# A change to a kernel

A Trainium2 kernel in raw Bass. Each change is traced through the code before it is run; then its result is given, and at the end why.

## The inputs

The reference program's inputs, by name, type and shape:

~~~text
L0_attn_a_hidden_states: float32 [2, 512, 512]
L0_attn_a_q_codes: int32 [512, 4096]
L0_attn_a_q_scales: float32 [4, 4096]
L0_attn_a_k_codes: int32 [512, 1024]
L0_attn_a_k_scales: float32 [4, 1024]
L0_attn_a_v_codes: int32 [512, 1024]
L0_attn_a_v_scales: float32 [4, 1024]
L0_attn_a_o_codes: int32 [4096, 512]
L0_attn_a_o_scales: float32 [32, 512]
L0_attn_b_Wq: float32 [512, 512]
L0_attn_b_Wk: float32 [512, 128]
L0_attn_b_Wv: float32 [512, 128]
L0_attn_b_Wo: float32 [512, 512]
L0_ffn_gate_w: float32 [8, 512]
L0_ffn_lora_A: float32 [8, 64, 512]
L0_ffn_lora_B: float32 [8, 512, 64]
~~~

## The kernel

This version passes the check below. Parts that the changes do not touch are left out, as marked.

~~~python
from contextlib import ExitStack
import numpy as np
import concourse.bass as bass
from concourse import mybir
F32 = mybir.dt.float32
F16 = mybir.dt.float16
BF16 = mybir.dt.bfloat16
I32 = mybir.dt.int32
U32 = mybir.dt.uint32
ALU = mybir.AluOpType
ACT = mybir.ActivationFunctionType
AX = mybir.AxisListType.X
P = 128
B, S, D = 2, 512, 512
TOK = B * S
NT = TOK // P
ST = S // P
KT = D // P
EPS = 1e-5
A_HEADS, KV_HEADS, A_HD = 32, 8, 128
# ... lines 21 to 27 stand in the diff
PROJ_DN_B = 2.0 ** -15
P_UP = 2.0 ** 15
MASKED = -1e30
S_OFF = [0, P, 3 * P, 6 * P]
TRI = 10 * P
S_BANK = [(0, 0), (1, 0), (0, P), (2, 0)]
# ... lines 34 to 36 left out
O_BANK = [6, 6, 6, 0, 1, 2, 6, 0]
# ... lines 38 to 41 left out
ROT_AT = [i for i, (n, _) in enumerate(PROJ) if n != "v"]
HEAD = 4
MID = {0: 4, 1: 5, 2: 7, 3: 9, 4: 10, 5: 11}
LATE = {1: 6, 2: 8}
# ... lines 46 to 51 stand in the diff
QUANT = ("q", "k", "v", "o")
QUANT_COLS = {"q": P, "k": P // 4, "v": P // 4, "o": P}
def T_BANK(unit):
    return (2, 7)[unit % 2]
def build(nc, t_in, out):
    ctx = ExitStack()
    with ctx:
        def sb(name, shape, dt):
            return ctx.enter_context(nc.sbuf_tensor(name, shape, dt))
        def sem(name):
            return ctx.enter_context(nc.semaphore(name))
        bank = [ctx.enter_context(nc.psum_tensor(f"bank{i}", [P, 512], F32)) for i in range(8)]
        x = sb("x", [P, NT, D], F32)
        xt_hi = sb("xt_hi", [P, KT, TOK], F16)
        xt_lo = sb("xt_lo", [P, KT, TOK], F16)
        xn = sb("xn", [P, 2, D], F32)
        ident = sb("ident", [P, P], F32)
# ... lines 69 to 74 left out
        iota_e = sb("iota_e", [P, EXPERTS], F32)
# ... lines 76 to 90 left out
        c_out_b = sb("c_out_b", [P, 1], F32)
        c_ffn = sb("c_ffn", [P, 1], F32)
        c_gate = sb("c_gate", [P, 1], F32)
# ... lines 94 to 99 left out
        def sa(name, shape, dt):
            return a_ctx.enter_context(nc.sbuf_tensor(name, shape, dt))
# ... lines 102 to 111 left out
        kvscale = sa("kvscale", [P, 2, KT, P], F32)
# ... lines 113 to 115 left out
        wq_hi = sa("wq_hi", [P, KT, 512], F16)
        wq_lo = sa("wq_lo", [P, KT, 512], F16)
        wkv_hi = sa("wkv_hi", [P, 2, KT, P], F16)
        wkv_lo = sa("wkv_lo", [P, 2, KT, P], F16)
# ... lines 120 to 137 left out
        a_ctx.close()
        qt_b = sb("qt_b", [P, B_HEADS // 2, TOK], F16)
        kt_b = sb("kt_b", [P, KV_HEADS, 2, TOK], F16)
        bv_hi = sb("bv_hi", [P, NT, KV_HEADS * B_HD], F16)
        bv_lo = sb("bv_lo", [P, NT, KV_HEADS * B_HD], F16)
        ctx_b = sb("ctx_b", [P, NT, D], F32)
# ... lines 144 to 161 stand in the diff
        rq1 = staged("rq1", [P, 2, D], F32)
        rq2 = staged("rq2", [P, 2, D], F32)
        rk1 = staged("rk1", [P, 2, P], F32)
        rk2 = staged("rk2", [P, 2, P], F32)
        q_stack = staged("q_stack", [P, 2, B_HEADS * B_ST], F16)
        k_stack = staged("k_stack", [P, 2, KV_HEADS * B_ST], F16)
        stage.close()
# ... lines 169 to 171 left out
        d_const, d_x, d_scale, d_raw, d_scr, d_out = (sem(n) for n in (
            "d_const", "d_x", "d_scale", "d_raw", "d_scr", "d_out"))
        consts, chain, amaxq_done, amaxw_done, redq, redw, invq_done, invw_done, scn_done, whi_done, wlo_done = (
            sem(n) for n in ("consts", "chain", "amaxq_done", "amaxw_done", "redq", "redw", "invq_done",
                             "invw_done", "scn_done", "whi_done", "wlo_done"))
        ln_stat, ln_rstd, xn_ready, xt_ps, xthi_done, xt_done = (sem(n) for n in (
            "ln_stat", "ln_rstd", "xn_ready", "xt_ps", "xthi_done", "xt_done"))
        d_q, d_kv, d_o = sem("d_q"), sem("d_kv"), sem("d_o")
        wfull_done = sem("wfull_done")
        whi, w32_done, q_code, kv_code, o_code = (sem(n) for n in ("whi", "w32_done", "q_code", "kv_code", "o_code"))
        q_w, kv_w, o_w = sem("q_w"), sem("kv_w"), sem("o_w")
        proj_ps, proj_read, rot_ready, rothi_done, rot_done, vhi_done = (sem(n) for n in (
            "proj_ps", "proj_read", "rot_ready", "rothi_done", "rot_done", "vhi_done"))
        s_ps, smax_done, shift_done, exp_done, rden_done, prob_done = (sem(n) for n in (
# ... lines 186 to 194 stand in the diff
        zeros_done, bt_ps, bt_act, bt_dve = (sem(n) for n in ("zeros_done", "bt_ps", "bt_act", "bt_dve"))
        bs_ps, bsmax, bshift, bexp, brden, bpt_ps, bpthi, bpt, bctx_ps, bctx = (sem(n) for n in (
            "bs_ps", "bsmax", "bshift", "bexp", "brden", "bpt_ps", "bpthi", "bpt", "bctx_ps", "bctx"))
        block = ctx.enter_context(nc.Block())
        N_CONST = 6
        @block.sync
        def _(sp):
# ... lines 202 to 210 left out
            for dst, src in ((ident, "ident"), (mask_f, "mask"), (cos_a, "cos_a"), (sin_a, "sin_a"),
                             (cos_b, "cos_b"), (sin_b, "sin_b")):
                sp.dma_start(dst[:], t_in[src]).then_inc(d_const, 16)
# ... lines 214 to 249 left out
            for t in range(NT):
                sp.wait_ge(y_added, NT + B * ST + t + 1)
# ... lines 252 to 254 left out
        def _(pool):
# ... lines 256 to 266 left out
            def dequant(n, code, scale, hi, lo):
                pool.tensor_tensor(hi, code, scale, ALU.mult).then_inc(whi, 1)
                pool.tensor_tensor(code, code, scale, ALU.mult).then_inc(w32_done, 1)
# ... lines 270 to 282 left out
            def rope_add(j, u, idx):
                pool.wait_ge(proj_read, 12 * j + idx + 1)
                pool.tensor_tensor(rt1[:, u % 2], rt1[:, u % 2], rt2[:, u % 2], ALU.add).then_inc(rot_ready, 1)
            def rope_lo(j, u, dst, src):
                pool.wait_ge(rothi_done, 10 * j + u + 1)
                pool.tensor_tensor(dst, rt1[:, u % 2], src, ALU.subtract).then_inc(rot_done, 1)
            rot_dst = [(k_lo[:, i], k_hi[:, i]) if n == "k" else (q_lo[:, i], q_hi[:, i])
                       for n, i in PROJ if n != "v"]
            def group(j, last):
                n0 = 10 * j + 6
                o_piece = {3: 0, 4: 1, 6: 2, 7: 3}
                for u in range(10):
# ... lines 295 to 302 left out
                    if u >= 8 and not last:
                        deq_kv(j + 1, u - 8, n0 + u - 4)
                if not last:
                    for g in range(KT):
# ... lines 307 to 309 left out
            for g in range(KT):
                deq_q(0, g, 2 + g)
            pool.wait_ge(amaxw_done, len(WEIGHTS))
            pool.partition_all_reduce(pow_w[:, 0:len(WEIGHTS)], amax_w[:, 0:len(WEIGHTS)], P,
                                      bass.bass_isa.ReduceOp.max).then_inc(redw, 1)
# ... lines 315 to 323 stand in the diff
                i2 = t % 2
                pool.wait_ge(bq_mul, t + 1)
                pool.tensor_tensor(rq1[:, i2], rq1[:, i2], rq2[:, i2], ALU.add).then_inc(bq_rot, 1)
                pool.wait_ge(bk_mul, t + 1)
                pool.tensor_tensor(rk1[:, i2], rk1[:, i2], rk2[:, i2], ALU.add).then_inc(bk_rot, 1)
                pool.wait_ge(bq_hi, t + 1)
                st = q_stack[:, i2].rearrange("p (h e a d) -> p h e a d", h=B_HEADS, e=2, a=2)
                rq = rq1[:, i2].rearrange("p (h d) -> p h d", d=B_HD).unsqueeze(2)
                pool.tensor_tensor(st[:, :, :, 1], rq.broadcast_to([P, B_HEADS, 2, B_HD]), st[:, :, :, 0],
# ... lines 333 to 338 stand in the diff
                act.wait_ge(xt_ps, NT * c + t + 1)
                act.activation(xt_hi[:, :, t * P:(t + 1) * P], bank[3 + t % 2][:].rearrange("p (k n) -> p k n", k=KT),
                               ACT.Copy, scale=X_UP).then_inc(xthi_done, 1)
            def codes(j, code, code_f, loaded, count, done):
                act.wait_ge(loaded, count)
                act.activation(code_f[:].rearrange("p a b -> p (a b)") if len(code_f.shape) == 3 else
                               code_f[:].rearrange("p i a b -> p (i a b)"),
                               code[:].rearrange("p a b -> p (a b)") if len(code.shape) == 3 else
                               code[:].rearrange("p i a b -> p (i a b)"), ACT.Copy, bias=-8.0).then_inc(done, 1)
            for t in range(NT):
                ln_hi(0, t)
# ... lines 350 to 353 left out
            for i, n in enumerate(WEIGHTS):
                act.activation(w_hi[n][:], raw[n], ACT.Copy, scale=inv_w[:, i:i + 1]).then_inc(whi_done, 1)
            rot_hi = [k_hi[:, i] if n == "k" else q_hi[:, i] for n, i in PROJ if n != "v"]
            def rope_hi(j, u):
                act.wait_ge(rot_ready, 10 * j + u + 1)
                act.activation(rot_hi[u], rt1[:, u % 2], ACT.Copy).then_inc(rothi_done, 1)
            def v_high(j, b):
                act.wait_ge(proj_ps, 12 * j + V_AT[b] + 1)
                act.activation(v_hi[:, b], bank[PROJ_BANK[V_AT[b]]][:], ACT.Copy, scale=PROJ_DN).then_inc(vhi_done, 1)
            def exps(n, i2, score, ready, done):
                for i in S_ORDER:
                    bk, o = S_BANK[i]
                    w = (i + 1) * P
                    c = S_PLACE[i]
                    if i != 2:
                        act.wait_ge(ready, 3 * n + bk + 1)
                    act.activation(prob[:, i2, S_OFF[i]:S_OFF[i] + w], bank[bk][:, o:o + w], ACT.Exp,
                                   bias=shift[:, i2, c:c + 1], scale=score[:, 0:1],
                                   accum_out=rsum[:, i2, c:c + 1]).then_inc(done, 1)
            def pt_high(base, piece, ps, done, scale, pt):
                w = S if piece < 2 else 2 * P
                act.wait_ge(ps, base + piece + 1)
                act.activation(pt[:, piece * S:piece * S + w], bank[PT_BANK[piece]][:, 0:w], ACT.Copy,
                               scale=scale).then_inc(done, 1)
            def ctx_high(j, s):
                act.wait_ge(ctx_ps, 8 * j + s + 1)
                act.activation(ctx_hi[:, s], bank[5][:], ACT.Copy, scale=1.0 / P_UP).then_inc(ctxhi_done, 1)
# ... lines 381 to 385 left out
            def group(j, last):
# ... lines 387 to 389 left out
                for s in range(8):
# ... lines 391 to 402 left out
                    if s == 3 and not last:
                        codes(j, kvcode, kvcode_f, d_kv, 64 * (j + 1) + 64, kv_code)
                    if s == 4 and not last:
# ... lines 406 to 409 left out
            act.wait_ge(wlo_done, len(WEIGHTS))
            with act.Fori(0, KV_HEADS - 1) as j:
                group(j, False)
# ... lines 413 to 430 stand in the diff
                act.wait_ge(bq_rot, t + 1)
                st = q_stack[:, i2].rearrange("p (h e a d) -> p h e a d", h=B_HEADS, e=2, a=2)
                rq = rq1[:, i2].rearrange("p (h d) -> p h d", d=B_HD).unsqueeze(2)
                act.activation(st[:, :, :, 0], rq.broadcast_to([P, B_HEADS, 2, B_HD]), ACT.Copy).then_inc(bq_hi, 1)
                act.wait_ge(bk_rot, t + 1)
                st = k_stack[:, i2].rearrange("p (h e a d) -> p h e a d", h=KV_HEADS, e=2, a=2)
                rk = rk1[:, i2].rearrange("p (h d) -> p h d", d=B_HD).unsqueeze(2)
# ... lines 438 to 450 stand in the diff
                h = P // 2
                kt = kt_b[:].rearrange("p (c e) f n -> p c e f n", e=2)
                for e in range(2):
                    for f in range(2):
                        last = act.activation(
# ... lines 456 to 467 stand in the diff
                    if not (first and s == 0):
                        for piece in range(3):
                            pt_high(3 * n - 3, piece, bpt_ps, bpthi, P_UP, ptb_hi[:, (s - 1) % 2])
                    exps(n, s % 2, c_score_b, bshift, bexp)
            b_group(0, True)
            with act.Fori(1, KV_HEADS) as j:
                b_group(j, False)
            for piece in range(3):
                pt_high(3 * (8 * KV_HEADS - 1), piece, bpt_ps, bpthi, P_UP, ptb_hi[:, 1])
            for t in range(NT):
                m_high(NT + t, 1.0 / P_UP)
            experts(1)
        @block.tensor
        def _(pe):
            def three(out_ap, a_hi, a_lo, b_hi, b_lo, k, n, stop=True):
                pe.matmul(out_ap, a_hi, b_hi, start=(k == 0), stop=False)
                pe.matmul(out_ap, a_hi, b_lo, start=False, stop=False)
                return pe.matmul(out_ap, a_lo, b_hi, start=False, stop=(stop and k == n - 1))
            def ln_t(c, t):
                i = NT * c + t
                pe.wait_ge(xn_ready, i + 1)
                if i >= 2:
                    pe.wait_ge(xt_done, i - 1)
                for k in range(KT):
                    mm = pe.transpose(bank[3 + t % 2][:, k * P:(k + 1) * P], xn[:, t % 2, k * P:(k + 1) * P], ident[:])
                mm.then_inc(xt_ps, 1)
            pe.wait_ge(d_const, 16 * N_CONST)
            for t in range(NT):
                ln_t(0, t)
            pe.wait_ge(chain, 3)
            pe.wait_ge(xt_done, NT)
            def project(j, idx):
# ... lines 500 to 512 left out
                if kind == "v":
                    for t in range(ST):
                        c0 = (b * ST + t) * P
                        for g in range(KT):
                            mm = three(o_ap[:, t * P:(t + 1) * P], xt_hi[:, g, c0:c0 + P], xt_lo[:, g, c0:c0 + P],
                                       wkv_hi[:, 1, g], wkv_lo[:, 1, g], g, KT)
                else:
                    for g in range(KT):
# ... lines 521 to 523 left out
                        mm = three(o_ap[:], a_hi, a_lo, xt_hi[:, g, cols], xt_lo[:, g, cols], g, KT)
                mm.then_inc(proj_ps, 1)
            def scores(j, s):
                b = s // GROUP
                pe.wait_ge(rot_done, 10 * j + ROT_AT.index(PROJ.index(("q", s))) + 1)
                for i in S_ORDER:
                    bk, o = S_BANK[i]
                    w = (i + 1) * P
                    if i != 2 and s:
                        pe.wait_ge(exp_done, 4 * (8 * j + s - 1) + bk + 2)
# ... lines 534 to 538 left out
                    mm = pe.matmul(bank[bk][:, o + w - P:o + w], ident_b[:], mask_b[:], start=False, stop=True)
                    if i != 0:
                        mm.then_inc(s_ps, 1)
            def transposes(n, piece, ready, need, ps, bk, i2):
                if piece == 0:
                    pe.wait_ge(ready, need)
                for k, tiles in enumerate([(0,), (1, 3), (2,)][piece]):
                    for i in range(tiles, ST):
                        o = T_OFF[tiles] - piece * S + (i - tiles) * P
                        mm = pe.transpose(bank[bk][:, o:o + P],
                                          prob[:, i2, S_OFF[i] + tiles * P:S_OFF[i] + (tiles + 1) * P], ident[:])
                mm.then_inc(ps, 1)
# ... lines 551 to 557 left out
            def a_pv(j, s):
# ... lines 559 to 563 left out
                for kt in (0, 1, 3, 2):
# ... lines 565 to 572 left out
                    mm = pe.matmul(o_ap, v_lo[:, b, vs], pt_hi[:, tc], start=False, stop=(kt == 2))
                mm.then_inc(ctx_ps, 1)
            def a_out(j, t):
# ... lines 576 to 585 left out
                ts = slice((t % ST) * P, (t % ST + 1) * P)
                for hh in range(GROUP):
                    if t == ST and hh == GROUP - 1:
                        pe.wait_ge(ctx_done, 8 * j + 8)
                    mm = three(bank[O_BANK[t]][:], ctx_hi[:, b * GROUP + hh, ts], ctx_lo[:, b * GROUP + hh, ts],
                               wo_hi[:, hh], wo_lo[:, hh], hh, GROUP)
                mm.then_inc(o_ps, 1)
            with pe.Fori(0, KV_HEADS) as j:
# ... lines 594 to 608 left out
                        a_out(j, O_LATE[s])
                a_transposes(j, 7)
                a_out(j, 3)
# ... lines 612 to 632 stand in the diff
                ts = slice(t * P, (t + 1) * P)
                for k in range(KT):
                    mm = three(out_ap, xt_hi[:, k, ts], xt_lo[:, k, ts], wh[:, k], wl[:, k], k, KT)
# ... lines 636 to 657 stand in the diff
                    bk = bank[T_BANK(5 * t + w)]
                    if w == 0:
                        pe.wait_ge(bq_lo, t + 1)
# ... lines 661 to 669 left out
                        pe.wait_ge(bt_dve, 2 * t + 1)
                    for c in range(4):
                        src = (q_stack[:, t % 2, (4 * w + c) * P:(4 * w + c + 1) * P] if w < 4 else
# ... lines 673 to 680 stand in the diff
                wide(bank[t % 2][:], t, "b_q", D).then_inc(bq_ps, 1)
                if t >= 2:
                    pe.wait_ge(bv_lo_done, t - 1)
                wide(bank[5 + t % 2][:, 0:2 * P], t, "b_kv", 2 * P).then_inc(bkv_ps, 1)
# ... lines 685 to 690 left out
            def b_scores(j, s, first):
                hh, b = s // B, s % B
                n = 8 * j + s
                for i in S_ORDER:
                    bk, o = S_BANK[i]
                    w = (i + 1) * P
                    if i != 2 and not (first and s == 0):
                        pe.wait_ge(bexp, 4 * n - 4 + bk + 2)
                    pe.matmul(bank[bk][:, o:o + w],
# ... lines 700 to 703 left out
                    mm = pe.matmul(bank[bk][:, o + w - P:o + w], ident_b[:], mask_b[:], start=False, stop=True)
                    if i != 0:
                        mm.then_inc(bs_ps, 1)
            def b_transposes(n, i2, first):
                for piece in range(3):
                    if not first:
                        pe.wait_ge(bpt, 3 * n - 3 + piece + 1)
                    transposes(n, piece, bexp, 4 * n + 4, bpt_ps, PT_BANK[piece], i2)
            def b_pv(j, s, first):
                b = s % B
                n = 8 * j + s
                if not first:
                    pe.wait_ge(bctx, n)
# ... lines 717 to 719 left out
                for i in range(ST):
                    o_ap = bank[5][:, i * B_HD:(i + 1) * B_HD]
                    for kt in range(i + 1):
                        tc = slice(T_OFF[kt] + (i - kt) * P, T_OFF[kt] + (i - kt + 1) * P)
                        vh, vl = bv_hi[:, b * ST + kt, vc], bv_lo[:, b * ST + kt, vc]
                        mm = three(o_ap, hi[:, tc], lo[:, tc], vh, vl, kt, i + 1)
                mm.then_inc(bctx_ps, 1)
# ... lines 727 to 735 left out
            b_group(0, True)
            with pe.Fori(1, KV_HEADS) as j:
                b_group(j, False)
# ... lines 739 to 747 stand in the diff
            off = 0
            dve.wait_ge(d_scale, 64)
            for i, n in enumerate(QUANT):
# ... lines 751 to 754 left out
            def power_of_two(value, inv, n, red, done):
# ... lines 756 to 758 left out
                dve.tensor_single_scalar(value[:, 0:n].bitcast(U32), value[:, 0:n].bitcast(U32), 0x7F800000,
                                         ALU.bitwise_and).then_inc(red, 1)
                dve.wait_ge(red, 3)
                dve.reciprocal(inv[:, 0:n], value[:, 0:n]).then_inc(red, 1)
                dve.wait_ge(red, 4)
                dve.tensor_scalar(inv[:, 0:n], inv[:, 0:n], W_UP, None, ALU.mult).then_inc(done, 1)
                dve.wait_ge(done, 1)
            def ln_stats(c, t):
                i = 3 * (NT * c + t)
                dve.bn_stats(bn[:, t], x[:, t]).then_inc(ln_stat, 1)
                dve.wait_ge(ln_stat, i + 1)
                dve.bn_aggr(mv[:, t], bn[:, t]).then_inc(ln_stat, 1)
                dve.wait_ge(ln_stat, i + 2)
                dve.tensor_scalar(mv[:, t, 1:2], mv[:, t, 1:2], EPS, None, ALU.add).then_inc(ln_stat, 1)
            def ln_norm(c, t):
                i = NT * c + t
                if i >= 2:
                    dve.wait_ge(xt_ps, i - 1)
                dve.wait_ge(ln_rstd, i + 1)
                dve.tensor_scalar(xn[:, t % 2], x[:, t], mv[:, t, 0:1], rstd[:, t:t + 1], ALU.subtract,
                                  ALU.mult).then_inc(xn_ready, 1)
            def ln_lo(c, t):
                dve.wait_ge(xthi_done, NT * c + t + 1)
                dve.scalar_tensor_tensor(out=xt_lo[:, :, t * P:(t + 1) * P],
                                         in0=bank[3 + t % 2][:].rearrange("p (k n) -> p k n", k=KT), scalar=X_UP,
                                         in1=xt_hi[:, :, t * P:(t + 1) * P], op0=ALU.mult,
                                         op1=ALU.subtract).then_inc(xt_done, 1)
            power_of_two(pow_q, inv_q, 4, redq, invq_done)
            off = 0
            for i, n in enumerate(QUANT):
                w = QUANT_COLS[n]
                dve.tensor_scalar(scn[:, off:off + w], scn[:, off:off + w], inv_q[:, i:i + 1], None,
                                  ALU.mult).then_inc(scn_done, 1)
# ... lines 792 to 796 left out
            dve.tensor_copy(ident_h[:], ident[:]).then_inc(chain, 1)
            dve.tensor_copy(ident_b[:], ident[:]).then_inc(chain, 1)
# ... lines 799 to 804 left out
            dve.tensor_tensor(c_score[:, 0:1], pow_q[:, 0:1], pow_q[:, 1:2], ALU.mult).then_inc(chain, 1)
            dve.tensor_tensor(c_out[:], pow_q[:, 2:3], pow_q[:, 3:4], ALU.mult).then_inc(chain, 1)
            dve.wait_ge(chain, 5)
            k_a = float(A_HD ** -0.5) / 16.0
            dve.tensor_scalar(c_score[:, 1:2], c_score[:, 0:1], -k_a, None, ALU.mult).then_inc(chain, 1)
            dve.tensor_scalar(c_out[:], c_out[:], 1.0 / (4.0 * W_UP), None, ALU.mult).then_inc(chain, 1)
            dve.wait_ge(chain, 7)
            dve.tensor_scalar(c_score[:, 0:1], c_score[:, 0:1], k_a, None, ALU.mult).then_inc(chain, 1)
# ... lines 813 to 817 left out
            for i, n in enumerate(WEIGHTS):
                dve.wait_ge(whi_done, i + 1)
                dve.scalar_tensor_tensor(out=w_lo[n][:], in0=raw[n], scalar=inv_w[:, i:i + 1], in1=w_hi[n][:],
                                         op0=ALU.mult, op1=ALU.subtract).then_inc(wlo_done, 1)
            p_a, p_b, p_q, p_kv, p_o, p_g = (pow_w[:, i:i + 1] for i in range(6))
            k_b = float(B_HD ** -0.5) / 1024.0
            dve.tensor_tensor(c_ffn[:], p_a, p_b, ALU.mult).then_inc(chain, 1)
            dve.tensor_tensor(c_score_b[:, 0:1], p_q, p_kv, ALU.mult).then_inc(chain, 1)
            dve.tensor_tensor(c_out_b[:], p_kv, p_o, ALU.mult).then_inc(chain, 1)
            dve.tensor_scalar(c_gate[:], p_g, 1.0 / (X_UP * W_UP), None, ALU.mult).then_inc(chain, 1)
            dve.wait_ge(chain, 12)
            dve.tensor_scalar(c_ffn[:], c_ffn[:], 1.0 / (32.0 * W_UP), None, ALU.mult).then_inc(chain, 1)
            dve.tensor_scalar(c_out_b[:], c_out_b[:], 1.0 / (32.0 * W_UP), None, ALU.mult).then_inc(chain, 1)
            dve.tensor_scalar(c_score_b[:, 1:2], c_score_b[:, 0:1], -k_b, None, ALU.mult).then_inc(chain, 1)
            dve.wait_ge(chain, 15)
            dve.tensor_scalar(c_score_b[:, 0:1], c_score_b[:, 0:1], k_b, None, ALU.mult).then_inc(chain, 1)
            dve.wait_ge(chain, 16)
            def rope(j, u, idx):
# ... lines 836 to 842 left out
                dve.tensor_tensor(rt1[:, u % 2], ps[:], cos_a[:], ALU.mult).then_inc(proj_read, 1)
            def v_low(j, b):
                dve.wait_ge(vhi_done, 2 * j + b + 1)
                dve.scalar_tensor_tensor(out=v_lo[:, b], in0=bank[PROJ_BANK[V_AT[b]]][:], scalar=PROJ_DN,
                                         in1=v_hi[:, b], op0=ALU.mult, op1=ALU.subtract).then_inc(proj_read, 1)
            def row_max(n, i2, ps, own, done, score):
                for bk, places in enumerate(((0, 1), (2,), (3,))):
                    dve.wait_ge(ps, 3 * n + bk + 1)
# ... lines 851 to 857 left out
                    dve.tensor_scalar(shift[:, i2, c0:c1], smax[:, i2, c0:c1], score[:, 1:2], None,
                                      ALU.mult).then_inc(done, 1)
            def pt_low(base, piece, hi_done, done, scale, hi, lo):
# ... lines 861 to 863 left out
                dve.scalar_tensor_tensor(out=lo[:, c], in0=bank[PT_BANK[piece]][:, 0:w], scalar=scale, in1=hi[:, c],
                                         op0=ALU.mult, op1=ALU.subtract).then_inc(done, 1)
            def normalise(j, s):
                n = 8 * j + s
                dve.wait_ge(exp_done, 4 * n + 4)
                dve.reciprocal(rden[:, s % 2], rsum[:, s % 2]).then_inc(rden_done, 1)
                dve.wait_ge(rden_done, n + 1)
                for i in range(ST):
# ... lines 872 to 874 left out
                    dve.tensor_scalar(pr, pr, rden[:, s % 2, c:c + 1], P_UP, ALU.mult, ALU.mult).then_inc(prob_done, 1)
            def ctx_low(j, s):
                dve.wait_ge(ctxhi_done, 8 * j + s + 1)
                dve.scalar_tensor_tensor(out=ctx_lo[:, s], in0=bank[5][:], scalar=1.0 / P_UP, in1=ctx_hi[:, s],
                                         op0=ALU.mult, op1=ALU.subtract).then_inc(ctx_done, 1)
            def o_add(j, t):
                dve.wait_ge(o_ps, NT * j + t + 1)
                dve.scalar_tensor_tensor(out=x[:, t], in0=bank[O_BANK[t]][:], scalar=c_out[:, 0:1], in1=x[:, t],
                                         op0=ALU.mult, op1=ALU.add).then_inc(o_added, 1)
# ... lines 884 to 888 left out
            with dve.Fori(0, KV_HEADS) as j:
# ... lines 890 to 907 left out
                for piece in range(3):
                    pt_low(24 * j + 21, piece, pthi_done, pt_done, 1.0, pt_hi, pt_lo)
                o_add(j, 3)
# ... lines 911 to 975 stand in the diff
            def rope_products(src, o1, o2, t):
                heads = src.shape[1] // B_HD
                cs = cos_b[:, t % ST].unsqueeze(1)
                s4 = src.rearrange("p (h a d) -> p h a d", a=2, d=H2)
                v2 = o2.rearrange("p (h a d) -> p h a d", a=2, d=H2)
                for a in range(2):
                    sn = sin_b[:, t % ST, a].unsqueeze(1)
                    dve.tensor_tensor(v2[:, :, a], s4[:, :, 1 - a], sn.broadcast_to([P, heads, H2]), ALU.mult)
                return dve.tensor_tensor(o1.rearrange("p (h d) -> p h d", d=H2), src.rearrange("p (h d) -> p h d", d=H2),
                                         cs.broadcast_to([P, 2 * heads, H2]), ALU.mult)
            def kv_low(t):
                dve.wait_ge(bk_hi, t + 1)
                st = k_stack[:, t % 2].rearrange("p (h e a d) -> p h e a d", h=KV_HEADS, e=2, a=2)
                rk = rk1[:, t % 2].rearrange("p (h d) -> p h d", d=B_HD).unsqueeze(2)
                dve.tensor_tensor(st[:, :, 1], rk.broadcast_to([P, KV_HEADS, 2, B_HD]), st[:, :, 0],
                                  ALU.subtract).then_inc(bk_lo, 1)
                dve.wait_ge(bv_hi_done, t + 1)
                dve.scalar_tensor_tensor(out=bv_lo[:, t], in0=bank[5 + t % 2][:, P:2 * P], scalar=PROJ_DN_B,
                                         in1=bv_hi[:, t], op0=ALU.mult, op1=ALU.subtract).then_inc(bv_lo_done, 1)
            def stack_out(t):
                for w in range(2, 4):
                    dve.wait_ge(bt_ps, 5 * t + w + 1)
# ... lines 998 to 1007 stand in the diff
                if t >= 2:
                    dve.wait_ge(bq_lo, t - 1)
                rope_products(bank[t % 2][:], rq1[:, t % 2], rq2[:, t % 2], t).then_inc(bq_mul, 1)
                dve.wait_ge(bkv_ps, t + 1)
                rope_products(bank[5 + t % 2][:, 0:P], rk1[:, t % 2], rk2[:, t % 2], t).then_inc(bk_mul, 1)
                if t:
                    stack_out(t - 1)
            kv_low(NT - 1)
            stack_out(NT - 1)
            def b_ctx(j, s):
# ... lines 1018 to 1020 left out
                dve.tensor_tensor(ctx_b[:, b * ST:(b + 1) * ST, bass.ds(j * (GROUP * B_HD) + hh * B_HD, B_HD)
                                        ].rearrange("p (u v) d -> p u v d", u=2),
                                  bank[5][:, 0:ST * B_HD].rearrange("p (u v d) -> p u v d", u=2, v=2),
                                  rden[:, s % 2].rearrange("p (v u) -> p u v", u=2).unsqueeze(3)
                                  .broadcast_to([P, 2, 2, B_HD]), ALU.mult).then_inc(bctx, 1)
            def b_low(n, i2):
                for piece in range(3):
                    pt_low(3 * n, piece, bpthi, bpt, P_UP, ptb_hi[:, i2], ptb_lo[:, i2])
            def b_group(j, first):
                for s in range(8):
# ... lines 1031 to 1038 left out
                    if not (first and s < 2):
                        dve.wait_ge(bctx, n - 1)
                    dve.wait_ge(bexp, 4 * n + 4)
                    dve.reciprocal(rden[:, s % 2], rsum[:, s % 2]).then_inc(brden, 1)
                    dve.wait_ge(brden, n + 1)
            b_group(0, True)
            with dve.Fori(1, KV_HEADS) as j:
                b_group(j, False)
# ... lines 1047 to 1056 stand in the diff
    inv = (np.float32(1.0) / np.float32(10000.0) ** (np.arange(0, A_HD, 2, dtype=np.float32) / np.float32(A_HD)))
    f = pos[:, None] * inv.astype(np.float32)[None, :]
    cos, sin = np.cos(f).T.astype(np.float32), np.sin(f).T.astype(np.float32)
    cos_a = np.concatenate([cos, cos]) * np.float32(PROJ_DN)
    sin_a = np.concatenate([sin, -sin]) * np.float32(PROJ_DN)
    theta, factor, hi, lo, ctx_len = 500000.0, 32.0, 4.0, 1.0, 1024
    idx = np.arange(0, B_HD, 2, dtype=np.float32) / np.float32(B_HD)
    freq = np.float32(1.0 / (2.0 * np.pi)) * (np.float32(theta) ** (-idx)).astype(np.float32)
    scaled = np.where(freq < lo / ctx_len, freq / np.float32(factor), freq)
    smooth = np.clip((ctx_len * freq - np.float32(lo)) / np.float32(hi - lo), 0.0, 1.0).astype(np.float32)
    mid = (1 - smooth) * (freq / np.float32(factor)) + smooth * freq
    freq = np.where((freq >= lo / ctx_len) & (freq <= hi / ctx_len), mid, scaled).astype(np.float32)
    phase = (np.float32(2.0 * np.pi) * pos)[:, None] * freq[None, :]
    table = lambda a: np.ascontiguousarray(
        (a.astype(np.float32) * np.float32(PROJ_DN_B)).reshape(ST, P, -1).transpose(1, 0, 2))
# ... lines 1072 to 1074 left out
    return {"ident": np.eye(P, dtype=np.float32), "mask": mask, "cos_a": cos_a.astype(np.float32),
            "sin_a": sin_a.astype(np.float32), "cos_b": table(np.cos(phase)), "sin_b": sin_b}
def kernel(**inputs):
# ... lines 1078 to 1081 left out
    tiles = lambda w: w.reshape(KT, P, -1).transpose(1, 0, 2).reshape(P, -1)
    def even_odd(w, heads):
        return w.reshape(-1, heads, A_HD // 2, 2).swapaxes(2, 3).reshape(w.shape)
    def by_group(w):
        return w.reshape(KT, P, KV_HEADS, -1).transpose(2, 1, 0, 3)
    def scales_by_group(w):
        return w.reshape(KT, KV_HEADS, -1).transpose(1, 0, 2).reshape(-1)
    q, k = even_odd(a[pre + "q_codes"], A_HEADS), even_odd(a[pre + "k_codes"], KV_HEADS)
    qs, ks = even_odd(a[pre + "q_scales"], A_HEADS), even_odd(a[pre + "k_scales"], KV_HEADS)
    lora_a, lora_b = a["L0_ffn_lora_A"], a["L0_ffn_lora_B"]
# ... lines 1092 to 1098 left out
        "lora_b": tiles(lora_b.transpose(0, 2, 1).reshape(EXPERTS * RANK, D)),
        "b_q": tiles(a["L0_attn_b_Wq"]), "b_o": tiles(a["L0_attn_b_Wo"]),
        "b_kv": tiles(np.concatenate([a["L0_attn_b_Wk"], a["L0_attn_b_Wv"]], axis=1)),
        "gate": tiles(a["L0_ffn_gate_w"].T),
# ... lines 1103 to 1112 left out
~~~

## The check

Each version is built for the chip and then run in the instruction-level simulator with its race detector on. The run must end, and the outputs must be finite and agree with the reference within bounds. A version can fail by a data race, a semaphore race, a deadlock, NaN or inf, wrong values, a read of memory that it has not written, or a refusal by the build. The simulator fills memory that was never written with NaN and refuses most reads of bytes that still belong to an earlier tile.

## Change 1, to the kernel above

~~~diff
--- before.py
+++ after.py
@@ -21,7 +21,7 @@
 GROUP = A_HEADS // KV_HEADS
 B_HEADS, B_HD = 32, 16
 B_ST = 4 * B_HD
-EXPERTS, RANK = 8, 64
+EXPERTS, RANK, TOP_K = 8, 64, 2
 X_UP = 2.0 ** 10
 W_UP = 2.0 ** 10
 PROJ_DN = 2.0 ** -18
@@ -46,6 +46,9 @@
 O_MID = {6: 1, 7: 2}
 O_LATE = {5: 0}
 T_OFF = {0: 0, 1: S, 3: S + 3 * P, 2: 2 * S}
+HALF = NT // 2
+GATE_BANK = [5, 7]
+MT_BANK = [2, 0]
 WEIGHTS = ("lora_a", "lora_b", "b_q", "b_kv", "b_o", "gate")
 W_COLS = {"lora_a": KT * EXPERTS * RANK, "lora_b": KT * D, "b_q": KT * D, "b_kv": KT * 2 * KV_HEADS * B_HD,
           "b_o": KT * D, "gate": KT * EXPERTS}
@@ -144,18 +147,20 @@
         hs = sb("hs", [P, 2, D], F32)
         mt_hi = sb("mt_hi", [P, 2, D], F16)
         mt_lo = sb("mt_lo", [P, 2, D], F16)
-        lg = sb("lg", [P, 2, 8], F32)
-        top = sb("top", [P, 2, 8], F32)
-        topi = sb("topi", [P, 2, 8], U32)
-        topf = sb("topf", [P, 2, 8], F32)
-        dif = sb("dif", [P, 2, 2], F32)
-        ex = sb("ex", [P, 2, 2], F32)
-        exs = sb("exs", [P, 2, 1], F32)
-        exr = sb("exr", [P, 2, 1], F32)
-        wgt = sb("wgt", [P, 2, 2], F32)
-        oh0 = sb("oh0", [P, 2, 8], F32)
-        oh1 = sb("oh1", [P, 2, 8], F32)
-        wfull = sb("wfull", [P, 2, 8], F32)
+        lg = sb("lg", [P, NT, EXPERTS], F32)
+        top = sb("top", [P, NT, 8], F32)
+        topi = sb("topi", [P, NT, 8], U32)
+        topf = sb("topf", [P, NT, TOP_K], F32)
+        dif = sb("dif", [P, NT, TOP_K], F32)
+        ex = sb("ex", [P, NT, TOP_K], F32)
+        exs = sb("exs", [P, NT, 1], F32)
+        exr = sb("exr", [P, NT, 1], F32)
+        wgt = sb("wgt", [P, NT, TOP_K], F32)
+        chosen = sb("chosen", [P, NT, TOP_K, EXPERTS], F32)
+        wfull = sb("wfull", [P, NT, EXPERTS], F32)
+        hidden_ = ExitStack()
+        hidden = hidden_.enter_context(nc.sbuf_tensor("hidden", [P, NT, EXPERTS * RANK], F32))
+        hidden_.close()
         stage = ExitStack()
         def staged(name, shape, dt):
             return stage.enter_context(nc.sbuf_tensor(name, shape, dt))
@@ -186,9 +191,9 @@
             "s_ps", "smax_done", "shift_done", "exp_done", "rden_done", "prob_done"))
         pt_ps, pthi_done, pt_done, ctx_ps, ctxhi_done, ctx_done, o_ps, o_added = (sem(n) for n in (
             "pt_ps", "pthi_done", "pt_done", "ctx_ps", "ctxhi_done", "ctx_done", "o_ps", "o_added"))
-        g_ps, lg_done, dif_done, ex_done, gch, h_ps, hs_done, mt_ps, mthi_done, mt_done, y_ps, y_added = (
-            sem(n) for n in ("g_ps", "lg_done", "dif_done", "ex_done", "gch", "h_ps", "hs_done", "mt_ps",
-                             "mthi_done", "mt_done", "y_ps", "y_added"))
+        g_ps, dif_done, ex_done, gate_step, h_ps, h_done, hs_done, mt_ps, mthi_done, mt_done, y_ps, y_added = (
+            sem(n) for n in ("g_ps", "dif_done", "ex_done", "gate_step", "h_ps", "h_done", "hs_done",
+                             "mt_ps", "mthi_done", "mt_done", "y_ps", "y_added"))
         bq_ps, bkv_ps, bq_mul, bk_mul, bq_rot, bk_rot, bq_hi, bk_hi, bv_hi_done, bq_lo, bk_lo, bv_lo_done = (
             sem(n) for n in ("bq_ps", "bkv_ps", "bq_mul", "bk_mul", "bq_rot", "bk_rot", "bq_hi", "bk_hi",
                              "bv_hi_done", "bq_lo", "bk_lo", "bv_lo_done"))
@@ -315,9 +320,21 @@
             with pool.Fori(0, KV_HEADS - 1) as j:
                 group(j, False)
             group(KV_HEADS - 1, True)
+            def weighted(ph):
+                for t in range(NT):
+                    if t % HALF == 0:
+                        pool.wait_ge(wfull_done, 2 * ph + t // HALF + 1)
+                    pool.wait_ge(h_done, NT * ph + t + 1)
+                    if t >= 2:
+                        pool.wait_ge(mt_ps, 2 * NT * ph + t - 1)
+                    pool.tensor_tensor(hs[:, t % 2].rearrange("p (e r) -> p e r", e=EXPERTS),
+                                       hidden[:, t].rearrange("p (e r) -> p e r", e=EXPERTS),
+                                       wfull[:, t].unsqueeze(2).broadcast_to([P, EXPERTS, RANK]),
+                                       ALU.mult).then_inc(hs_done, 1)
             for t in range(NT):
                 ln_rsqrt(1, t)
             pool.memset(kt_b[:], 0.0).then_inc(zeros_done, 1)
+            weighted(0)
             for t in range(NT):
                 ln_rsqrt(2, t)
             for t in range(NT):
@@ -333,6 +350,7 @@
                                    ALU.subtract).then_inc(bq_lo, 1)
             for t in range(NT):
                 ln_rsqrt(3, t)
+            weighted(1)
         @block.scalar
         def _(act):
             def ln_hi(c, t):
@@ -413,18 +431,24 @@
             group(KV_HEADS - 1, True)
             def m_high(m, src_scale):
                 act.wait_ge(mt_ps, m + 1)
-                act.activation(mt_hi[:, m % 2], bank[2][:], ACT.Copy, scale=src_scale).then_inc(mthi_done, 1)
+                act.activation(mt_hi[:, m % 2], bank[MT_BANK[m % 2]][:], ACT.Copy, scale=src_scale).then_inc(mthi_done, 1)
+            def gate_exp(ph, h):
+                ts = slice(h * HALF, (h + 1) * HALF)
+                act.wait_ge(dif_done, 2 * ph + h + 1)
+                act.activation(ex[:, ts], dif[:, ts], ACT.Exp, scale=c_gate[:, 0:1]).then_inc(ex_done, 1)
             def experts(ph):
                 c = 1 + 2 * ph
-                m0 = ph * 2 * NT
+                ln_hi(c, 0)
                 for t in range(NT):
-                    ln_hi(c, t)
-                    f = NT * ph + t
-                    act.wait_ge(dif_done, f + 1)
-                    act.activation(ex[:, t % 2], dif[:, t % 2], ACT.Exp, accum_out=exs[:, t % 2]).then_inc(ex_done, 1)
-                    if t:
-                        m_high(m0 + t - 1, PROJ_DN_B)
-                m_high(m0 + NT - 1, PROJ_DN_B)
+                    if t + 1 < NT:
+                        ln_hi(c, t + 1)
+                    act.wait_ge(h_ps, NT * ph + t + 1)
+                    act.activation(hidden[:, t], bank[t % 2][:], ACT.Copy).then_inc(h_done, 1)
+                    if t == HALF + 1:
+                        gate_exp(ph, 0)
+                gate_exp(ph, 1)
+                for t in range(NT):
+                    m_high(ph * 2 * NT + t, PROJ_DN_B)
             experts(0)
             def stack_high(t):
                 i2 = t % 2
@@ -438,13 +462,15 @@
                 act.activation(st[:, :, 0], rk.broadcast_to([P, KV_HEADS, 2, B_HD]), ACT.Copy).then_inc(bk_hi, 1)
                 act.wait_ge(bkv_ps, t + 1)
                 act.activation(bv_hi[:, t], bank[5 + t % 2][:, P:2 * P], ACT.Copy, scale=PROJ_DN_B).then_inc(bv_hi_done, 1)
-            def stack_out(t):
+            def q_out(t):
                 ts = slice(t * P, (t + 1) * P)
                 for w in range(2):
                     act.wait_ge(bt_ps, 5 * t + w + 1)
                     act.activation(qt_b[:, 4 * w:4 * w + 4, ts],
                                    bank[T_BANK(5 * t + w)][:].rearrange("p (c n) -> p c n", c=4),
                                    ACT.Copy).then_inc(bt_act, 1)
+            def k_out(t):
+                ts = slice(t * P, (t + 1) * P)
                 act.wait_ge(bt_ps, 5 * t + 5)
                 if t == 0:
                     act.wait_ge(zeros_done, 1)
@@ -456,12 +482,17 @@
                             kt[f * h:(f + 1) * h, :, e, f, ts],
                             bank[T_BANK(5 * t + 4)][e * h:(e + 1) * h].rearrange("p (c n) -> p c n", c=4), ACT.Copy)
                 last.then_inc(bt_act, 1)
-            for t in range(NT):
-                ln_hi(2, t)
+            ln_hi(2, 0)
+            for t in range(NT):
+                if t + 1 < NT:
+                    ln_hi(2, t + 1)
                 if t:
-                    stack_out(t - 1)
+                    q_out(t - 1)
                 stack_high(t)
-            stack_out(NT - 1)
+                if t:
+                    k_out(t - 1)
+            q_out(NT - 1)
+            k_out(NT - 1)
             def b_group(j, first):
                 for s in range(8):
                     n = 8 * j + s
@@ -612,21 +643,30 @@
                 a_pv(j, 7)
                 for t in range(ST, NT):
                     a_out(j, t)
-            def back(m, src, name):
-                if m >= 1:
-                    pe.wait_ge(mt_done, m)
-                for k in range(KT):
-                    mm = pe.transpose(bank[2][:, k * P:(k + 1) * P], src[:, k * P:(k + 1) * P], ident[:])
-                mm.then_inc(mt_ps, 1)
-                pe.wait_ge(mt_done, m + 1)
-                if m >= 2:
-                    pe.wait_ge(y_added, m - 1)
+            def backs(m0, src, name, ready, count):
+                def turn(t):
+                    m = m0 + t
+                    pe.wait_ge(ready, count(t))
+                    if m >= 2:
+                        pe.wait_ge(mt_done, m - 1)
+                    bk = bank[MT_BANK[m % 2]]
+                    for k in range(KT):
+                        mm = pe.transpose(bk[:, k * P:(k + 1) * P], src(t)[:, k * P:(k + 1) * P], ident[:])
+                    mm.then_inc(mt_ps, 1)
                 wh = w_hi[name][:].rearrange("p (k n) -> p k n", k=KT)
                 wl = w_lo[name][:].rearrange("p (k n) -> p k n", k=KT)
-                for k in range(KT):
-                    ks = slice(k * P, (k + 1) * P)
-                    mm = three(bank[6 + m % 2][:], mt_hi[:, m % 2, ks], mt_lo[:, m % 2, ks], wh[:, k], wl[:, k], k, KT)
-                mm.then_inc(y_ps, 1)
+                turn(0)
+                for t in range(NT):
+                    m = m0 + t
+                    if t + 1 < NT:
+                        turn(t + 1)
+                    pe.wait_ge(mt_done, m + 1)
+                    if m >= 2:
+                        pe.wait_ge(y_added, m - 1)
+                    for k in range(KT):
+                        ks = slice(k * P, (k + 1) * P)
+                        mm = three(bank[6 + m % 2][:], mt_hi[:, m % 2, ks], mt_lo[:, m % 2, ks], wh[:, k], wl[:, k], k, KT)
+                    mm.then_inc(y_ps, 1)
             def wide(out_ap, t, name, n):
                 wh = w_hi[name][:].rearrange("p (k n) -> p k n", k=KT)
                 wl = w_lo[name][:].rearrange("p (k n) -> p k n", k=KT)
@@ -636,22 +676,18 @@
                 return mm
             def experts(ph):
                 c = 1 + 2 * ph
-                m0 = ph * 2 * NT
+                ln_t(c, 0)
                 for t in range(NT):
-                    f = NT * ph + t
-                    ln_t(c, t)
+                    if t + 1 < NT:
+                        ln_t(c, t + 1)
                     pe.wait_ge(xt_done, NT * c + t + 1)
-                    if f:
-                        pe.wait_ge(lg_done, f)
-                    wide(bank[5][:, 0:EXPERTS], t, "gate", EXPERTS).then_inc(g_ps, 1)
-                    if f >= 2:
-                        pe.wait_ge(hs_done, f - 1)
+                    e0 = t % HALF * EXPERTS
+                    wide(bank[GATE_BANK[t // HALF]][:, e0:e0 + EXPERTS], t, "gate", EXPERTS).then_inc(g_ps, 1)
+                    if t >= 2:
+                        pe.wait_ge(h_done, NT * ph + t - 1)
                     wide(bank[t % 2][:], t, "lora_a", D).then_inc(h_ps, 1)
-                    if t:
-                        pe.wait_ge(hs_done, f)
-                        back(m0 + t - 1, hs[:, (t - 1) % 2], "lora_b")
-                pe.wait_ge(hs_done, NT * ph + NT)
-                back(m0 + NT - 1, hs[:, (NT - 1) % 2], "lora_b")
+                pe.wait_ge(h_done, NT * ph + NT)
+                backs(ph * 2 * NT, lambda t: hs[:, t % 2], "lora_b", hs_done, lambda t: NT * ph + t + 1)
             experts(0)
             def stack_t(t):
                 for w in range(5):
@@ -673,8 +709,10 @@
                                k_stack[:, t % 2, c * P:(c + 1) * P])
                         mm = pe.matmul(bk[:, c * P:(c + 1) * P], src, ident_h[:], start=True, stop=True)
                     mm.then_inc(bt_ps, 1)
-            for t in range(NT):
-                ln_t(2, t)
+            ln_t(2, 0)
+            for t in range(NT):
+                if t + 1 < NT:
+                    ln_t(2, t + 1)
                 pe.wait_ge(xt_done, NT * 2 + t + 1)
                 if t >= 2:
                     pe.wait_ge(bq_mul, t - 1)
@@ -739,9 +777,7 @@
             b_transposes(8 * KV_HEADS - 1, 1, False)
             b_pv(KV_HEADS - 1, 6, False)
             b_pv(KV_HEADS - 1, 7, False)
-            pe.wait_ge(bctx, 8 * KV_HEADS)
-            for t in range(NT):
-                back(NT + t, ctx_b[:, t], "b_o")
+            backs(NT, lambda t: ctx_b[:, t], "b_o", bctx, lambda t: 8 * KV_HEADS)
             experts(1)
         @block.vector
         def _(dve):
@@ -911,65 +947,72 @@
                 ctx_low(j, 7)
                 for t in range(ST, NT):
                     o_add(j, t)
-            def gate(ph, t):
-                f = NT * ph + t
-                i2 = t % 2
-                g0 = 7 * f
-                dve.wait_ge(g_ps, f + 1)
-                dve.tensor_copy(lg[:, i2], bank[5][:, 0:EXPERTS]).then_inc(lg_done, 1)
-                dve.wait_ge(lg_done, f + 1)
-                dve.max(top[:, i2], lg[:, i2]).then_inc(gch, 1)
-                dve.wait_ge(gch, g0 + 1)
-                dve.tensor_scalar(dif[:, i2], top[:, i2, 0:2], top[:, i2, 0:1], c_gate[:, 0:1], ALU.subtract,
-                                  ALU.mult).then_inc(dif_done, 1)
-                dve.max_index(topi[:, i2], top[:, i2], lg[:, i2]).then_inc(gch, 1)
-                dve.wait_ge(gch, g0 + 2)
-                dve.tensor_copy(topf[:, i2], topi[:, i2]).then_inc(gch, 1)
-                dve.wait_ge(ex_done, f + 1)
-                dve.reciprocal(exr[:, i2], exs[:, i2]).then_inc(gch, 1)
-                dve.wait_ge(gch, g0 + 4)
-                dve.tensor_scalar(wgt[:, i2], ex[:, i2], exr[:, i2], None, ALU.mult).then_inc(gch, 1)
-                dve.wait_ge(gch, g0 + 5)
-                dve.tensor_scalar(oh0[:, i2], iota_e[:], topf[:, i2, 0:1], wgt[:, i2, 0:1], ALU.is_equal,
-                                  ALU.mult).then_inc(gch, 1)
-                dve.tensor_scalar(oh1[:, i2], iota_e[:], topf[:, i2, 1:2], wgt[:, i2, 1:2], ALU.is_equal,
-                                  ALU.mult).then_inc(gch, 1)
-                dve.wait_ge(gch, g0 + 7)
-                dve.tensor_tensor(wfull[:, i2], oh0[:, i2], oh1[:, i2], ALU.add).then_inc(wfull_done, 1)
-                dve.wait_ge(wfull_done, f + 1)
-                dve.wait_ge(h_ps, f + 1)
-                dve.tensor_tensor(hs[:, i2].rearrange("p (e r) -> p e r", e=EXPERTS),
-                                  bank[t % 2][:].rearrange("p (e r) -> p e r", e=EXPERTS),
-                                  wfull[:, i2].unsqueeze(2).broadcast_to([P, EXPERTS, RANK]), ALU.mult).then_inc(hs_done, 1)
+            steps = [0]
+            def step(ins):
+                ins.then_inc(gate_step, 1)
+                steps[0] += 1
+                dve.wait_ge(gate_step, steps[0])
+            def gate(ph, h):
+                ts = slice(h * HALF, (h + 1) * HALF)
+                tiles = range(h * HALF, (h + 1) * HALF)
+                pair = [P, HALF, TOP_K]
+                all_e = [P, HALF, TOP_K, EXPERTS]
+                dve.wait_ge(g_ps, NT * ph + (h + 1) * HALF)
+                step(dve.tensor_copy(lg[:, ts], bank[GATE_BANK[h]][:, 0:HALF * EXPERTS].rearrange(
+                    "p (t e) -> p t e", t=HALF)))
+                for t in tiles:
+                    last = dve.max(top[:, t], lg[:, t])
+                step(last)
+                dve.tensor_tensor(dif[:, ts], top[:, ts, 0:TOP_K], top[:, ts, 0:1].broadcast_to(pair),
+                                  ALU.subtract).then_inc(dif_done, 1)
+                for t in tiles:
+                    last = dve.max_index(topi[:, t], top[:, t], lg[:, t])
+                step(last)
+                step(dve.tensor_copy(topf[:, ts], topi[:, ts, 0:TOP_K]))
+                step(dve.tensor_tensor(chosen[:, ts], iota_e[:].unsqueeze(1).unsqueeze(1).broadcast_to(all_e),
+                                       topf[:, ts].unsqueeze(3).broadcast_to(all_e), ALU.is_equal))
+                dve.wait_ge(ex_done, 2 * ph + h + 1)
+                step(dve.tensor_tensor(exs[:, ts], ex[:, ts, 0:1], ex[:, ts, 1:2], ALU.add))
+                step(dve.reciprocal(exr[:, ts], exs[:, ts]))
+                step(dve.tensor_tensor(wgt[:, ts], ex[:, ts], exr[:, ts].broadcast_to(pair), ALU.mult))
+                step(dve.tensor_tensor(chosen[:, ts], chosen[:, ts], wgt[:, ts].unsqueeze(3).broadcast_to(all_e),
+                                       ALU.mult))
+                dve.tensor_tensor(wfull[:, ts], chosen[:, ts, 0], chosen[:, ts, 1], ALU.add).then_inc(wfull_done, 1)
             def m_low(m, scale):
                 dve.wait_ge(mthi_done, m + 1)
-                dve.scalar_tensor_tensor(out=mt_lo[:, m % 2], in0=bank[2][:], scalar=scale, in1=mt_hi[:, m % 2],
+                dve.scalar_tensor_tensor(out=mt_lo[:, m % 2], in0=bank[MT_BANK[m % 2]][:], scalar=scale, in1=mt_hi[:, m % 2],
                                          op0=ALU.mult, op1=ALU.subtract).then_inc(mt_done, 1)
             def y_add(m, t, factor):
                 dve.wait_ge(y_ps, m + 1)
                 dve.scalar_tensor_tensor(out=x[:, t], in0=bank[6 + m % 2][:], scalar=factor[:, 0:1], in1=x[:, t],
                                          op0=ALU.mult, op1=ALU.add).then_inc(y_added, 1)
-                dve.wait_ge(y_added, m + 1)
+            def y_adds(m0, scale, factor, after):
+                m_low(m0, scale)
+                for t in range(NT):
+                    if t + 1 < NT:
+                        m_low(m0 + t + 1, scale)
+                    y_add(m0 + t, t, factor)
+                    if after is not None:
+                        dve.wait_ge(y_added, m0 + t + 1)
+                        ln_stats(after, t)
             def experts(ph, after):
                 c = 1 + 2 * ph
-                m0 = ph * 2 * NT
                 ln_norm(c, 0)
+                ln_norm(c, 1)
+                ln_lo(c, 0)
                 for t in range(NT):
-                    ln_lo(c, t)
+                    if c == 1 and t + 3 < NT:
+                        ln_stats(c, t + 3)
                     if t + 1 < NT:
-                        ln_norm(c, t + 1)
-                    gate(ph, t)
-                    if t:
-                        m_low(m0 + t - 1, PROJ_DN_B)
-                        y_add(m0 + t - 1, t - 1, c_ffn)
-                        if after is not None:
-                            ln_stats(after, t - 1)
-                m_low(m0 + NT - 1, PROJ_DN_B)
-                y_add(m0 + NT - 1, NT - 1, c_ffn)
-                if after is not None:
-                    ln_stats(after, NT - 1)
+                        ln_lo(c, t + 1)
+                    if t + 2 < NT:
+                        ln_norm(c, t + 2)
+                    if t == HALF:
+                        gate(ph, 0)
+                gate(ph, 1)
+                y_adds(ph * 2 * NT, PROJ_DN_B, c_ffn, after)
             dve.wait_ge(o_added, NT * KV_HEADS)
-            for t in range(NT):
+            for t in range(3):
                 ln_stats(1, t)
             experts(0, 2)
             H2 = B_HD // 2
@@ -998,10 +1041,13 @@
                     dve.tensor_copy(qt_b[:, 4 * w:4 * w + 4, t * P:(t + 1) * P],
                                     bank[T_BANK(5 * t + w)][:].rearrange("p (c n) -> p c n", c=4)).then_inc(bt_dve, 1)
             ln_norm(2, 0)
-            for t in range(NT):
-                ln_lo(2, t)
+            ln_norm(2, 1)
+            ln_lo(2, 0)
+            for t in range(NT):
                 if t + 1 < NT:
-                    ln_norm(2, t + 1)
+                    ln_lo(2, t + 1)
+                if t + 2 < NT:
+                    ln_norm(2, t + 2)
                 if t:
                     kv_low(t - 1)
                 dve.wait_ge(bq_ps, t + 1)
@@ -1047,10 +1093,7 @@
             b_low(8 * KV_HEADS - 1, 1)
             b_ctx(KV_HEADS - 1, 6)
             b_ctx(KV_HEADS - 1, 7)
-            for t in range(NT):
-                m_low(NT + t, 1.0 / P_UP)
-                y_add(NT + t, t, c_out_b)
-                ln_stats(3, t)
+            y_adds(NT, 1.0 / P_UP, c_out_b, 3)
             experts(1, None)
 def constants():
     pos = np.arange(S, dtype=np.float32)
~~~

### Trace

1. Hunks in order.
- Constants: `TOP_K`, `HALF = 4`, `GATE_BANK = [5, 7]`, `MT_BANK = [2, 0]`.
- Buffers: gate tensors become per-tile, `chosen` replaces `oh0`/`oh1`, and `hidden` (16 KiB per partition) is opened and closed before `stage`.
- Semaphores: `lg_done`, `gch` out; `gate_step`, `h_done` in.
- Pool: `weighted(ph)`.
- ACT: `m_high` bank, `gate_exp`, new `experts`, `stack_out` split into `q_out`/`k_out`, `ln_hi` one tile ahead.
- PE: `back` becomes pipelined `backs`; `ln_t` one ahead; gate columns in banks 5/7.
- DVE: batched `gate`, `y_adds`, `ln_norm` two ahead, only three early `ln_stats(1, t)`.

2. Space. `hidden` is 8·512·4 = 16384 bytes. The staged set after it starts at the same point: 4+4+1+1+8+2 = 20 KiB, so the peak there does not rise. Gate tensors grow from about 0.6 KiB to about 2 KiB. The full total depends on omitted declarations; growth is small.

3. Does `hidden` collide with `rq1`, `rq2`, `q_stack`? In phase 0, ACT writes it, then Pool reads it before `hs_done`. PE `turn(7)` waits `hs_done` 8, and only later issues the `b_q` matmul whose `bq_ps` admits the first `rq1` write. `q_stack` and `k_stack` follow from `bq_rot`, `bk_rot`. In phase 1 the first `hidden` write needs `h_ps` 9, which PE issues after `backs(NT, ...)` with `bctx` 64. By then every staged reader and every B-attention matmul has finished. Buffers declared at 169-171 are unseen, but attention-B users end at that same `bctx` 64. Both directions are ordered.

4. Does `hidden` or `lg` overwrite live A-phase bytes? DVE passes `o_added` 64 before `ln_stats(1, 0)`, and `xn_ready`, PE, `h_ps` follow from it. The kt_b memset still follows `ln_rsqrt(1, 7)`. Ordered.

5. Reduced early statistics. DVE does tiles 0,1,2, then in the loop t=0 → 3, t=1 → 4, t=4 → 7. `ln_norm(1, t+2)` at t=0 needs tile 2 and at t=1 tile 3, each already issued. The `ln_stat` counts remain in tile order, so `3*(NT*c+t)` stays right. `ln_stats(2, t)` overwrites `mv[:, t]` only after `ln_norm(1, t)`, which itself waited for Pool's `ln_rstd`.

6. xn and banks 3/4. `ln_norm` of i waits `xt_ps` i-1, the transpose of i-2. At c=1: i=8 wants 7, i=9 wants 8, i=10 wants 9, which PE gives by `ln_t(1,0)`. `ln_t` waits `xt_done` i-1, so both readers of that bank are done. xt_hi tile overwrites in later phases sit behind `xt_ps`, issued after the previous phase's matmuls.

7. Deadlock around the first gate. DVE at t=4: `ln_lo(5)` gives `xt_done` 14, `ln_norm(6)` gives `xn_ready` 15, then `gate(0,0)` waits `g_ps` 4 (PE t=3), raises `dif_done` 1, and waits `ex_done` 1. ACT gives that at t=5, after `ln_hi(6)` (`xt_ps` 15) and `h_ps` 6. PE at t=5 needs `xn_ready` 15, `xt_done` 13 and 14, `h_done` 4: all available without DVE leaving the gate. PE t=6 wants `xn_ready` 16, produced after the gate. The last trip: `g_ps` 8 needs `xt_done` 16; `ex_done` 2 needs `h_ps` 8 and `dif_done` 2. No cycle.

8. Gate banks. Tiles 0..3 use columns 0..31 of bank 5, tiles 4..7 of bank 7. Each group's start clears written bits over the bank; does it destroy finished neighbours? The Trainium skill's PSUM page says bits are cleared, not data, and the groups run one after another, so values stand. DVE reads bank 5 only after `g_ps` 4, when PE writes bank 7: no same-bank collision. Does y of m=1 hit bank 7 before the lg copy? It needs `mt_done` 2, from `m_low(1)`, after `gate(0,1)`. In phase 1, bank 7 was last read by `y_add(15)`, before `ln_norm(3, 0)`; closed.

9. Gate arithmetic and shapes. `lg` copy is [P,4,8]. `top` and `topi` use an increment on the last of four instructions; the DVE queue is strict FIFO and its later dependent instruction waits on that last increment. Nine `step` calls per gate, counted in Python outside any loop register. `chosen` is [P,4,2,8], three free dims; every broadcast matches. `dif` is now unscaled, and Exp takes `scale=c_gate[:, 0:1]`, so the exponent is as before; ACT sees `c_gate` since DVE passed `chain` 16 long before `dif_done`. `exs` adds the two ex columns, replacing `accum_out`. `wfull` sums both choices: same weights. `iota_e` has its old reader engine; its producer line is omitted.

10. Pool. All operands of `weighted` are SBUF. At t=2, ph=0 it waits `mt_ps` 1 (tile 0 transposed), at t=7 `mt_ps` 6; ph=1, t=2 waits 17. `hs` reuse is covered. `wfull_done` 1, 2, then 3, 4 match one increment per gate. Phase 1's wfull write follows phase 0's reads through `hs_done`, PE and `g_ps`.

11. `backs`. Order: turn 0, turn 1, y 0, turn 2, y 1. turn(m) comes after y(m-2) on PE, so `mt_ps` m+1 permits ACT to rewrite `mt_hi[m % 2]`. turn(m) waits `mt_done` m-1, covering both readers of bank 2 or 0. y(m) waits `y_added` m-1. Bank 0 also held lora output: `h_done` NT*ph+NT precedes turn. Phase-1 lora writes bank 0 after PE's `mt_done` 16. DVE: `m_low(0)`, `m_low(1)`, `y_add(0)`, `m_low(2)`; turn(2) needs only `mt_done` 1 and y(0). At m=8 banks 2 and 0 held B scores, finished by `bctx` 64. Everything progresses.

12. `ln_stats(after, t)` reads x after `y_added` m0+t+1. The final phase omits it, but the output queue waits `NT + B * ST + t + 1` = 17+t.

13. Stack phase. Could `stack_high(t)` overwrite q_stack or k_stack still read by PE? Slot t%2 belongs to stack_t(t-2), needing `bt_ps` 5t-5. ACT has passed `bt_ps` 5(t-1)+1 in `q_out(t-1)`. Closed, though the old wait was stronger. `bt_act` order stays w0, w1, w4 per tile.

14. Cycle there? For t=3: ACT reaches `ln_hi(2,4)` after `k_out(1)`, which needs stack_t(1)'s fifth piece, DVE `kv_low(1)` and `stack_out(1)`, both in DVE trip 2. DVE trip 2 needs `xthi_done` of tile 3, given at the start of ACT trip 2. PE `ln_t(2,4)` needs `ln_norm(2,4)`, also DVE trip 2. The position of stack_t in PE's trip is in omitted lines; with tile t-1 handled in trip t, as the other engines do, it flows. Bank 2/7 handover from `m_low`/`y_add` of phase 0 sits behind `xt_done` 17.

15. Weighing: no fault found. The riskiest access is `hidden` sharing bytes with the staged buffers, closed by PE's `pe.wait_ge(ready, count(t))` on `hs_done` and later on `bctx`. Residual doubt: unseen space total, unseen stack_t placement. The forecast is a pass.

Verdict before the run: it passes the check (chance of passing: 88 in 100).

### Result

The version passed the check.

## Why change 1 passed

A near version deadlocked:

~~~text
DeadlockException: Deadlock detected!
simulate(): machine quiescent with 37 timeline(s) still parked — deadlock:
  core 0 I-129: parked on SemWait { wait: SyncWait { sync_type: semaphore, id: 166, ant_name: Some("y_added"), wait_mode: sem_ge_imm, wait_value: Some(17), wait_reg: None }, receive_overhead_ns: 0 }
  core 0 I-1609: parked on SemWait { wait: SyncWait { sync_type: semaphore, id: 162, ant_name: Some("mt_ps"), wait_mode: sem_ge_imm, wait_value: Some(10), wait_reg: None }, receive_overhead_ns: 8 }
[cut]
~~~

From that version to this one:

~~~diff
--- before.py
+++ after.py
@@ -644,8 +644,8 @@
                 for t in range(ST, NT):
                     a_out(j, t)
-            def backs(m0, src, name, ready, ready0):
+            def backs(m0, src, name, ready, count):
                 def turn(t):
                     m = m0 + t
-                    pe.wait_ge(ready, ready0 + t + 1)
+                    pe.wait_ge(ready, count(t))
                     if m >= 2:
                         pe.wait_ge(mt_done, m - 1)
@@ -688,5 +688,5 @@
                     wide(bank[t % 2][:], t, "lora_a", D).then_inc(h_ps, 1)
                 pe.wait_ge(h_done, NT * ph + NT)
-                backs(ph * 2 * NT, lambda t: hs[:, t % 2], "lora_b", hs_done, NT * ph)
+                backs(ph * 2 * NT, lambda t: hs[:, t % 2], "lora_b", hs_done, lambda t: NT * ph + t + 1)
             experts(0)
             def stack_t(t):
@@ -778,5 +778,5 @@
             b_pv(KV_HEADS - 1, 6, False)
             b_pv(KV_HEADS - 1, 7, False)
-            backs(NT, lambda t: ctx_b[:, t], "b_o", bctx, 8 * KV_HEADS - 1)
+            backs(NT, lambda t: ctx_b[:, t], "b_o", bctx, lambda t: 8 * KV_HEADS)
             experts(1)
         @block.vector
~~~

The easiest break is the shared `backs`, used for two sources whose ready counts grow differently. `turn(t)` executes `pe.wait_ge(ready, count(t))`. In the expert calls Pool adds one `hs_done` per tile, so `NT * ph + t + 1` is right. In `backs(NT, ..., bctx, lambda t: 8 * KV_HEADS)` all 64 `bctx` increments are made by B attention, and nothing raises the semaphore during the eight turns, so the threshold must stay 64.

The near version waited for `ready0 + t + 1` with `ready0` = 63. Turn 0 asks for 64 and passes, raising `mt_ps` to 9. Turn 1 asks for 65, which never comes. The message fits: a wait for `mt_ps` 10 is `m_high(9)`, and a wait for `y_added` 17 is the output queue's first, `NT + B * ST + 0 + 1`. PE's own parked wait is likely in the cut part.

The rule comes from the code: a threshold above the total of all increments never passes. The rest of the pipeline holds by `mt_done` m-1 before bank reuse and `y_added` m-1 before reuse of banks 6 and 7. The pass covers the simulator; a chip run is not run.

The trace in hindsight. The forecast was right. Step 11 came nearest, tracing the bank and buffer waits of `backs`, but never evaluated `count(t)` for `bctx` beyond the first turn; step 15 quoted the line for another purpose, the sharing of `hidden`.

False in step 11: "turn(2) needs only `mt_done` 1 and y(0)". It also needs `hs_done` 3, which `weighted` can raise since `mt_ps` 1 is already given. Step 2's "about 0.6 KiB" is 512 bytes as declared.

Steps 2, 3 and 14 rested on left-out lines: the space total, the buffers after `stage.close()`, and the place of `stack_t`. The pass settles these three for the simulator.

To carry over. When one helper is made to serve several callers with a wait threshold that depends on the trip, evaluate it for each caller at the first, second and last trip, and compare it with all the increments that semaphore ever gets.
